# Top-k threshold bisection: scaled totals from the tensor engine, with the step on the vector engine reduced to one clamp

A Trainium2 kernel in raw Bass, reviewed for correctness before it was run.

## The reference

~~~python
import numpy as np
import jax
import jax.numpy as jnp
def _softmax(x, axis=-1):
    return jax.nn.softmax(x, axis=axis)
def _gelu(x):
    return jax.nn.gelu(x, approximate=True)
def _silu(x):
    return jax.nn.silu(x)
def _sigmoid(x):
    return jax.nn.sigmoid(x)
def _layernorm(x, axis=-1, eps=1e-05):
    m = jnp.mean(x, axis=axis, keepdims=True)
    v = jnp.var(x, axis=axis, keepdims=True)
    return (x - m) / jnp.sqrt(v + eps)
def _scatter_add(tgt, idx, src, axis=0):
    return tgt.at[idx].add(src)
def _segment_sum(src, seg, n):
    return jax.ops.segment_sum(src, seg, n)
kernel_name = 'mk_cond_resid_d2_seqx_r4_352840'
def setup_inputs(seed: int=0):
    np.random.seed(seed)
    _w = jnp.asarray
    def _rec_inputs():
        import jax
        import jax.numpy as jnp
        _rk = jax.random.key(seed)
        x = 8.748e-05 + 1 * jax.random.normal(jax.random.fold_in(_rk, 1), (4, 512, 512), jnp.float32)
        _lenS = 512 - jax.random.randint(jax.random.fold_in(_rk, 7), (4,), 0, max(1, 512 // 4) + 1, jnp.int32)
        _lenS2 = 512 - jax.random.randint(jax.random.fold_in(_rk, 8), (4,), 0, max(1, 512 // 4) + 1, jnp.int32)
        fside_BxSx1_0 = -0.00499425 + 1.0058 * jax.random.normal(jax.random.fold_in(_rk, 11), (4, 512, 1), jnp.float32)
        cond_2048 = 0.00513981 + 1.0024 * jax.random.normal(jax.random.fold_in(_rk, 12), (4, 512), jnp.float32)
        return (x, fside_BxSx1_0, cond_2048)
    x, fside_BxSx1_0, cond_2048 = _rec_inputs()
    def _L0_cond_setup():
        import jax, jax.numpy as jnp
        import numpy as np
        G, N, K = (16, 512, 5120)
        key = jax.random.key(seed)
        k1, k2, k3 = jax.random.split(key, 3)
        return {'emb_s': jax.random.normal(k1, (G, N, 1), dtype=jnp.float32), 'emb_t': jax.random.normal(k2, (G, 1, N), dtype=jnp.float32), 'attention_weights': jax.random.normal(k3, (G, N, N), dtype=jnp.float32), 'k': K}
    _L0_cond_all = _L0_cond_setup()
    _L0_cond_in = {k: v for k, v in _L0_cond_all.items() if k in ()}
    del _L0_cond_all
    def _L1_cond_setup():
        import jax, jax.numpy as jnp
        import numpy as np
        DIM = 512
        H = 16
        DH = 128
        INNER = H * DH
        MLP = 4 * DIM
        B, T = (2, 512)
        EPS = 1e-06
        def _ln(x):
            mu = jnp.mean(x, axis=-1, keepdims=True)
            var = jnp.var(x, axis=-1, keepdims=True)
            return (x - mu) * jax.lax.rsqrt(var + EPS)
        key = jax.random.key(seed)
        ks = jax.random.split(key, 12)
        s = 0.02
        return {'x': jax.random.normal(ks[0], (B, T, DIM), jnp.float32), 'timestep_embed': jax.random.normal(ks[1], (B, DIM), jnp.float32), 'ada_w': jax.random.normal(ks[2], (DIM, 6 * DIM), jnp.float32) * s, 'ada_b': jnp.zeros((6 * DIM,), jnp.float32), 'qkv_w': jax.random.normal(ks[3], (DIM, 3 * INNER), jnp.float32) * s, 'qkv_b': jnp.zeros((3 * INNER,), jnp.float32), 'out_w': jax.random.normal(ks[4], (INNER, DIM), jnp.float32) * s, 'out_b': jnp.zeros((DIM,), jnp.float32), 'ffn_w1': jax.random.normal(ks[5], (DIM, MLP), jnp.float32) * s, 'ffn_b1': jnp.zeros((MLP,), jnp.float32), 'ffn_w2': jax.random.normal(ks[6], (MLP, DIM), jnp.float32) * s, 'ffn_b2': jnp.zeros((DIM,), jnp.float32)}
    _L1_cond_all = _L1_cond_setup()
    _L1_cond_in = {k: v for k, v in _L1_cond_all.items() if k in ('ada_w', 'ada_b', 'qkv_w', 'qkv_b', 'out_w', 'out_b', 'ffn_w1', 'ffn_b1', 'ffn_w2', 'ffn_b2')}
    del _L1_cond_all
    return {'x': x, 'fside_BxSx1_0': fside_BxSx1_0, 'cond_2048': cond_2048, 'L1_cond_ada_w': _L1_cond_in['ada_w'], 'L1_cond_ada_b': _L1_cond_in['ada_b'], 'L1_cond_qkv_w': _L1_cond_in['qkv_w'], 'L1_cond_qkv_b': _L1_cond_in['qkv_b'], 'L1_cond_out_w': _L1_cond_in['out_w'], 'L1_cond_out_b': _L1_cond_in['out_b'], 'L1_cond_ffn_w1': _L1_cond_in['ffn_w1'], 'L1_cond_ffn_b1': _L1_cond_in['ffn_b1'], 'L1_cond_ffn_w2': _L1_cond_in['ffn_w2'], 'L1_cond_ffn_b2': _L1_cond_in['ffn_b2']}
def reference(x, fside_BxSx1_0, cond_2048, L1_cond_ada_w, L1_cond_ada_b, L1_cond_qkv_w, L1_cond_qkv_b, L1_cond_out_w, L1_cond_out_b, L1_cond_ffn_w1, L1_cond_ffn_b1, L1_cond_ffn_w2, L1_cond_ffn_b2):
    import jax
    import jax.numpy as jnp
    def _L0_cond_ref(emb_s, emb_t, attention_weights, k):
        import jax, jax.numpy as jnp
        import numpy as np
        G, N, K = (16, 512, 5120)
        g, n = (emb_s.shape[0], emb_s.shape[1])
        adj = emb_s * emb_t
        att = jax.nn.softmax(attention_weights, axis=-1) * (1.0 / np.sqrt(n).astype(np.float32))
        adj = adj * att
        diag = jnp.arange(n)
        adj = adj.at[:, diag, diag].set(-jnp.inf)
        flat = adj.reshape(g, n * n)
        _, idx = jax.lax.top_k(flat, k)
        rows = jnp.arange(g)[:, None]
        out = jnp.zeros((g, n * n), dtype=adj.dtype).at[rows, idx].set(1.0)
        return out.reshape(g, n, n)
    def _L1_cond_ref(x, timestep_embed, ada_w, ada_b, qkv_w, qkv_b, out_w, out_b, ffn_w1, ffn_b1, ffn_w2, ffn_b2):
        import jax, jax.numpy as jnp
        import numpy as np
        DIM = 512
        H = 16
        DH = 128
        INNER = H * DH
        MLP = 4 * DIM
        B, T = (2, 512)
        EPS = 1e-06
        def _ln(x):
            mu = jnp.mean(x, axis=-1, keepdims=True)
            var = jnp.var(x, axis=-1, keepdims=True)
            return (x - mu) * jax.lax.rsqrt(var + EPS)
        Bc, Tc, D = x.shape
        ada = (timestep_embed @ ada_w + ada_b)[:, None, :]
        shift1, scale1, gate1, shift2, scale2, gate2 = jnp.split(ada, 6, axis=-1)
        x1 = _ln(x) * (1.0 + scale1) + shift1
        qkv = (x1 @ qkv_w + qkv_b).reshape(Bc, Tc, 3, H, DH)
        q, k, v = (qkv[:, :, 0], qkv[:, :, 1], qkv[:, :, 2])
        scale = DH ** (-0.5)
        attn = jnp.einsum('bthd,bshd->bhts', q, k) * scale
        attn = jax.nn.softmax(attn, axis=-1)
        attn_out = jnp.einsum('bhts,bshd->bthd', attn, v).reshape(Bc, Tc, INNER)
        attn_out = attn_out @ out_w + out_b
        x = x + gate1 * attn_out
        x2 = _ln(x) * (1.0 + scale2) + shift2
        h = jax.nn.gelu(x2 @ ffn_w1 + ffn_b1, approximate=False)
        x = x + gate2 * (h @ ffn_w2 + ffn_b2)
        return x
    x = x + _L0_cond_ref(fside_BxSx1_0, cond_2048[:, None, :], x, 5120)
    x = x + _L1_cond_ref(x, cond_2048, L1_cond_ada_w, L1_cond_ada_b, L1_cond_qkv_w, L1_cond_qkv_b, L1_cond_out_w, L1_cond_out_b, L1_cond_ffn_w1, L1_cond_ffn_b1, L1_cond_ffn_w2, L1_cond_ffn_b2)
    return x
_drawn_inputs = setup_inputs
def setup_inputs(seed=0):
    import zlib
    import numpy as np
    out = dict(_drawn_inputs(seed))
    spreads = {'L1_cond_ada_b': (0.0, 0.363),
     'L1_cond_qkv_b': (0.0, 0.385),
     'L1_cond_out_b': (0.0, 0.359),
     'L1_cond_ffn_b1': (0.0, 0.672),
     'L1_cond_ffn_b2': (0.0, 0.361)}
    factors = {}
    for name, (base, spread) in spreads.items():
        noise = np.random.default_rng([zlib.crc32(name.encode()), seed]).standard_normal(out[name].shape)
        drawn = base * np.exp(spread * noise) if base else spread * noise
        out[name] = jnp.asarray(drawn.astype(out[name].dtype))
    for name, factor in factors.items():
        out[name] = (out[name] * factor).astype(out[name].dtype)
    return out
~~~

## The kernel before

This version passed the check below.

Parts that the change does not touch are left out, as marked.

~~~python
from contextlib import ExitStack
import numpy as np
import concourse.bass as bass
from concourse import mybir
F32 = mybir.dt.float32
F32R = mybir.dt.float32r
I32 = mybir.dt.int32
U16 = mybir.dt.uint16
BF16 = mybir.dt.bfloat16
F16 = mybir.dt.float16
ALU = mybir.AluOpType
ACT = mybir.ActivationFunctionType
AX = mybir.AxisListType
P = 128
B, T, D = 4, 512, 512
H, DH = 16, 128
F = 2048
KTOP = 5120
EPS = 1e-6
SCALE = DH ** -0.5
C = D // P
NT = T // P
KC = F // P
HALF = 1024
QUAD = 4
NHALF = 48
NQKV = 24
NUNIT = 12
STEPS = 32
LEVEL = 16
NCOUNT = T * T // P // 2
EXACT = "counts up to 2048 are exact in float16"
FIRST_TOTAL = 5
HEAD_STEPS = H - FIRST_TOTAL
ROWS = (slice(0, T // 2), slice(T // 2, T))
Y_PIECES = C + 1
LNS = 3
BANKS = {"out": (7, 4, 5, 6, 7), "mlp_out": (4, 5, 6, 7)}
TOP_BIT = float(1 << (LEVEL - 1))
COLS = {}
_at = 0
for _name, _n in (("bq", H), ("bk", H), ("bv", H), ("ob", C), ("b1", KC), ("b2", C),
                  ("ada_b", 6 * C), ("s", B * NT), ("cond", C * B)):
    COLS[_name] = (_at, _at + _n)
    _at += _n
NCOLS = _at
def bisection_slots():
    places = [("out", u, r) for u in range(1, 4) for r in range(4)][2:-4]
    places += [("mlp_in", u, r) for u in range(4) for r in range(4) if (u or r == 3) and (u < 3 or r)]
    places += [("mlp_out", u, r) for u in range(4) for r in range(4)]
    del places[LEVEL - HEAD_STEPS]
    return {place: HEAD_STEPS + n for n, place in enumerate(places[:STEPS - HEAD_STEPS])}
SLOTS = bisection_slots()
RANK_SLOT = ("mlp_out", 1, 1)
LN1_SLOT = ("mlp_out", 3, 1)
ADA_STEP = 8
def places():
    place = {}
# ... lines 59 to 77 left out
PLACE = places()
PLACES = [(region, half) for region in range(2) for half in range(2)]
# ... lines 80 to 85 left out
TURN, USES = turns()
def is_first(b):
    return isinstance(b, int) and b == 0
def block_kernel(nc, x, cond, weights, ada_w, cols, out):
    ctx = ExitStack()
    with ctx:
        here = [(nc.sbuf_base + 31) // 32 * 32]
        def at(name, shape, dt, offset):
            return nc.alloc_sbuf_tensor_at(name, shape, dt, offset=offset)
        def room(nbytes):
            offset = here[0]
            here[0] += (nbytes + 31) // 32 * 32
            assert here[0] <= nc.sbuf_usable_end, here[0]
            return offset
        def new(name, shape, dt):
            n = 4 if dt in (F32, F32R, I32) else 2
            for s in shape[1:]:
                n *= s
            return at(name, shape, dt, room(n))
        xm = new("xm", [P, NT, D], F32)
        adj = new("adj", [P, NT, D], F32)
# ... lines 107 to 113 left out
        act_at = room(2 * KC * T * 4)
        act = at("act", [P, 2, KC, T], F32R, act_at)
        adaw = at("adaw", [P, C, 6 * D], F32, act_at)
        prob_at = room(NT * T * 4)
        prob = at("prob", [P, NT, T], F32, prob_at)
        xr = at("xr", [P, NT, D], F32, prob_at)
        pt_at = room(2 * NT * T * 4)
        probT = at("probT", [P, 2, NT, T], F32R, pt_at)
        low = at("low", [P, NT * T], F32, pt_at)
        eqm = at("eqm", [P, NT * T], BF16, pt_at + NT * T * 4)
        gtm = at("gtm", [P, NT * T], BF16, pt_at + NT * T * 6)
        v_at = room(2 * 2 * NT * T * 4)
        v = at("v", [P, 2, 2, NT, QUAD * DH], F32R, v_at)
        yT = at("yT", [P, C, T], F32, v_at)
        z = at("z", [P, NT, D], F32, v_at + 8192)
        x2 = at("x2", [P, NT, D], F32, v_at + 16384)
        tmp = at("tmp", [P, 4, T], F32, v_at + 24576)
        tb = new("tb", [P, T], F32)
        flip = tb[:, :].bitcast(I32)
        passed_v = tb[:, :].bitcast(BF16)
        passed_s = new("passed_s", [P, NCOUNT], BF16)
        small = new("small", [P, NCOLS], F32)
        ident = new("ident", [P, P], F32)
        ones = new("ones", [P, P], F16)
        minus_half = new("minus_half", [P, P], F16)
        before = new("before", [P, P], F16)
        ada = new("ada", [P, 6 * C, B], F32)
        ada1 = new("ada1", [P, 2 * C], F32)
        ada2 = new("ada2", [P, 4 * C], F32)
        scur = new("scur", [P, NT], F32)
        rowmax = new("rowmax", [P, NT], F32)
        nbias = new("nbias", [P, NT], F32)
        nxmax = new("nxmax", [P, NT], F32)
        nxsum = new("nxsum", [P, NT], F32)
        rowsum = new("rowsum", [P, NT], F32)
        rinv = new("rinv", [P, NT], F32)
        stats = new("stats", [P, NT, 2, 6], F32)
        meanvar = new("meanvar", [P, NT, 2], F32)
        var = new("var", [P, NT], F32)
        std = new("std", [P, NT], F32)
        rstd = new("rstd", [P, NT], F32)
        newt = new("newt", [P, NT], F32)
        cand = new("cand", [P, 1], F32)
        step_up = new("step_up", [P, 1], F32)
        cnt_v = new("cnt_v", [P, 1], F16)
        cnt_s = new("cnt_s", [P, 1], F16)
        n_gt = new("n_gt", [P, 1], F16)
        n_eq = new("n_eq", [P, 1], F16)
        need = new("need", [P, 1], F32)
        table = new("table", [P, 1], F32)
        rank0 = new("rank0", [P, 1], F32)
        def col(name, i):
            return small[:, COLS[name][0] + i:COLS[name][0] + i + 1]
        scratch = nc.dram_tensor("split_weights", (NHALF, P, 2, HALF), F32, kind="Internal").ap()
        bank = [ctx.enter_context(nc.psum_tensor(f"bank{i}", [P, 512], F32)) for i in range(8)]
        def total(step):
            return bank[6 if step < HEAD_STEPS else 3]
        def sem(name):
            return ctx.enter_context(nc.semaphore(name))
        small_in, ada_in, xn_in, tb_in = sem("small_in"), sem("ada_in"), sem("xn_in"), sem("tb_in")
        xr_in = sem("xr_in")
        raw_in = [sem("raw_in0"), sem("raw_in1")]
        ident_zero, consts_ready = sem("ident_zero"), sem("consts_ready")
        w_hi, w_ready = sem("w_hi"), sem("w_ready")
        w_saved = {place: sem(f"w_saved{place[0]}{place[1]}") for place in PLACES}
# ... lines 179 to 201 left out
        STORE_CREDIT = 16
# ... lines 203 to 220 left out
        def _(sp):
# ... lines 222 to 268 left out
            def first_sequence():
# ... lines 270 to 278 left out
                for place in PLACES:
                    sp.wait_ge(w_saved[place], 16 * USES[place])
            def sequence(b, last=False):
                load_v(b, 0)
                load_qk(b, 0)
# ... lines 284 to 302 left out
            for place in PLACES:
                sp.sem_inc(w_in[place], 16 * USES[place])
            sp.dma_start(small[:, :], cols).then_inc(small_in, 16)
            load_x(0)
            for c in range(C):
                sp.dma_start(adaw[:, c, :], ada_w[c * P:(c + 1) * P, :]).then_inc(ada_in, 16)
            load_x_again(0)
            first_sequence()
            with sp.Fori(1, B - 1) as b:
                sequence(b)
            sequence(B - 1, last=True)
            store(B - 1)
            sp.wait_ge(out_stored, 16 * B + STORE_CREDIT)
        @block.gpsimd
        def _(pool):
            minus_inf = pool.to_reg(float("-inf"))
            nc.gpsimd.memset(ident[:, :], 0.0).then_inc(ident_zero, 1)
            nc.gpsimd.memset(ones[:, :], 1.0).then_inc(ident_zero, 1)
            nc.gpsimd.memset(minus_half[:, :], -0.5).then_inc(consts_ready, 1)
            pool.wait_ge(ident_zero, 2)
            nc.gpsimd.affine_select(out=ident[:, :], in_=ident[:, :], compare_op=ALU.not_equal, fill=1.0,
                                    base=0, pattern=[[-1, P]], channel_multiplier=1).then_inc(consts_ready, 1)
            nc.gpsimd.affine_select(out=before[:, :], in_=ones[:, :], compare_op=ALU.is_gt, fill=0.0,
                                    base=0, pattern=[[1, P]], channel_multiplier=-1).then_inc(consts_ready, 1)
            def clear_diagonal(t):
                wait_apart(pool, adj_ready, t + 1)
                nc.gpsimd.affine_select(out=adj[:, :, :], in_=adj[:, :, :], compare_op=ALU.not_equal,
                                        fill=minus_inf, base=0, pattern=[[-1, NT], [1, T]],
                                        channel_multiplier=-NT).then_inc(diag_done, 1)
            def split_lo(n):
                region, half = PLACE[n]
                span = slice(half * HALF, (half + 1) * HALF)
                pool.wait_ge(w_hi, n + 1)
                nc.gpsimd.tensor_tensor(w[:, region, 1, span], wraw[:, n % 2, :],
                                        w[:, region, 0, span].bitcast(F32), ALU.subtract)\
                    .then_inc(w_ready, 1)
            def add_greater(t):
                pool.wait_ge(xr_in, t * 16 + 16)
                x_rows = xr[:, :, :].rearrange("p i d -> p (i d)")
                pool.wait_ge(ties_counted, t + 1)
                nc.gpsimd.tensor_tensor(x_rows, x_rows, gtm[:, :], ALU.add).then_inc(x_gt_ready, 1)
            def first_sequence():
                for n in range(NHALF):
# ... lines 346 to 357 left out
        def _(act_e):
            def topk_exp(t):
                for i in range(NT):
                    act_e.wait_ge(xmax_ready, t * NT + (i + 1))
                    ins = nc.scalar.activation(adj[:, i, :], adj[:, i, :], ACT.Exp, bias=nxmax[:, i:i + 1],
                                               accum_out=nxsum[:, i:i + 1])
                ins.then_inc(xexp_done, 1)
            def topk_count(t, step):
                src = keys16[:, NCOUNT:, 1] if step < LEVEL else low[:, NCOUNT:]
                act_e.wait_ge(cand_ready, t * STEPS + (step + 1))
                with nc.allow_low_precision(reason=EXACT):
                    nc.scalar.activation(passed_s[:, :], src, ACT.Sign, bias=cand[:, :], scale=-1.0,
                                         accum_out=cnt_s[:, :]).then_inc(counted_s, 1)
            def ln_root(k, lo=0, hi=NT):
                act_e.wait_ge(var_ready, k + 1)
                nc.scalar.activation(std[:, lo:hi], var[:, lo:hi], ACT.Sqrt).then_inc(std_ready, 1)
            def ln_hi(k, shift, scale1, rows=slice(0, T)):
                for c in range(C):
                    act_e.wait_ge(zt_done, k * C + (c + 1))
                    nc.scalar.activation(tmp[:, c, rows], bank[c][:, rows], ACT.Identity,
                                         bias=shift[:, c:c + 1], scale=scale1[:, c:c + 1]).then_inc(xt_full, 1)
                    nc.scalar.activation(xT[:, 0, c, rows], bank[c][:, rows], ACT.Identity,
                                         bias=shift[:, c:c + 1], scale=scale1[:, c:c + 1]).then_inc(xt_hi, 1)
            def split_hi(b, n, freed, count):
                if not is_first(b):
                    return
                region, half = PLACE[n]
                act_e.wait_ge(freed, count)
                if TURN[n]:
                    act_e.wait_ge(w_saved[PLACE[n]], 16 * TURN[n])
                act_e.wait_ge(raw_in[n % 2], 16 * (n // 2 + 1))
                nc.scalar.copy(w[:, region, 0, half * HALF:(half + 1) * HALF], wraw[:, n % 2, :])\
                    .then_inc(w_hi, 1)
# ... lines 391 to 414 left out
            def v_part(b, idx):
                act_e.wait_ge(v_done, b * H + (idx + 1))
                if idx == QUAD:
                    act_e.wait_ge(out_stored, b * 16 + STORE_CREDIT)
                bk = bank[4 + idx] if idx < 4 else bank[7]
                nc.scalar.copy(v[:, (idx // 4) % 2, 0, idx % 4, :], bk[:, :]).then_inc(v_hi, 1)
            def qk_part(b, h):
                act_e.wait_ge(q_done, b * H + (h + 1))
                nc.scalar.activation(qk[:, 0, 0, :], bank[4 if h else 1][:, :], ACT.Identity,
                                     bias=col("bq", h))\
                    .then_inc(q_hi, 1)
                act_e.wait_ge(k_done, b * H + (h + 1))
                nc.scalar.activation(qk[:, 1, 0, :], bank[5 if h else 2][:, :], ACT.Identity,
                                     bias=col("bk", h))\
                    .then_inc(k_hi, 1)
            def head(b, h, last):
                for i in range(NT):
                    if h == 0 and i == 1:
                        split_v(b, 1, 1)
                    act_e.wait_ge(nbias_ready, b * (H * NT) + (h * NT + i + 1))
                    nc.scalar.activation(prob[:, i, :], bank[i][:, :], ACT.Exp, bias=nbias[:, i:i + 1],
                                         scale=SCALE, accum_out=rowsum[:, i:i + 1]).then_inc(exp_done, 1)
# ... lines 437 to 442 left out
                for j in range(NT):
                    act_e.wait_ge(pt_done, b * (H * NT) + (h * NT + j + 1))
                    nc.scalar.copy(probT[:, 0, j, :], bank[j][:, :]).then_inc(pt_hi, 1)
                if FIRST_TOTAL <= h + 1 and not last:
# ... lines 447 to 451 left out
                refill(b, h, 0)
                act_e.wait_ge(pv_done, b * H + (h + 1))
                nc.scalar.activation(act[:, 0, h, :], bank[6][:, :], ACT.Identity, bias=col("bv", h))\
                    .then_inc(o_hi, 1)
                refill(b, h, 1)
            def refill(b, h, half):
                if h in (3, 7):
                    split_v(b, h // QUAD + 2, half)
                elif h == 11:
                    split_unit(b, 0, half)
            def sequence(b, last=False):
                split_qk(b, 0)
                split_qk(b, 1)
# ... lines 465 to 491 left out
                for f in range(KC):
                    next_count(("mlp_in", f // 4, f % 4))
                    act_e.wait_ge(f_done, b * KC + (f + 1))
                    if f >= 4:
                        act_e.wait_ge(h_lo, b * KC + (f - 3))
                    nc.scalar.activation(tmp[:, f % 4, :], bank[4 + f % 4][:, :], ACT.Gelu,
                                         bias=col("b1", f)).then_inc(g_done, 1)
                    nc.scalar.activation(act[:, 0, f, :], bank[4 + f % 4][:, :], ACT.Gelu,
                                         bias=col("b1", f)).then_inc(h_hi, 1)
                    if f % 4 == 3:
                        split_unit(b, 6 + f // 4, 0)
                    elif f % 4 == 1 and f > 4:
                        split_unit(b, 5 + f // 4, 1)
                for u in range(4):
                    for r in range(4):
                        next_count(("mlp_out", u, r))
                        if r == 1 and u < 3:
                            split_unit(b, 9 + u, 1)
                        elif r == 3 and u < 2:
                            split_unit(b, 10 + u, 0)
                            if u == 1 and not last:
                                ln_root(b * LNS + LNS)
                        elif not last and (u, r) in ((2, 3), (3, 1)):
                            split_v(b + 1, 0, u - 2)
                if not last:
                    ln_hi(b * LNS + LNS, ada1[:, 0:C], ada1[:, C:2 * C])
            act_e.wait_ge(small_in, 16)
            act_e.wait_ge(consts_ready, 3)
            topk_exp(0)
            for step in range(STEPS):
                topk_count(0, step)
            split_v(0, 0)
            ln_root(0)
            ln_hi(0, ada1[:, 0:C], ada1[:, C:2 * C])
            sequence(0)
            with act_e.Fori(1, B - 1) as b:
                sequence(b)
            sequence(B - 1, last=True)
        @block.vector
        def _(dve):
            V = nc.vector
            def count(t, step):
                src = keys16[:, :NCOUNT, 1] if step < LEVEL else low[:, :NCOUNT]
                with nc.allow_low_precision(reason=EXACT):
                    V.tensor_scalar(passed_v, src, cand[:, :], None, op0=ALU.is_ge, op1=ALU.add,
                                    accum_out=cnt_v[:, :]).then_inc(counted_v, 1)
            def start_level(t, step):
                V.memset(cand[:, :], TOP_BIT - 0.5).then_inc(cand_ready, 1)
                dve.drain()
                count(t, step)
            def topk_rowmax(t):
                dve.wait_ge(xn_in, t * 16 + 16)
                for i in range(NT):
                    V.tensor_reduce(nxmax[:, i:i + 1], adj[:, i, :], AX.X, ALU.max, negate=True)\
                        .then_inc(xmax_ready, 1)
                if isinstance(t, int):
                    dve.wait_ge(small_in, 16)
                src = small[:, COLS["s"][0]:COLS["s"][1]].rearrange("p (b i) -> p b i", b=B)
                V.tensor_copy(scur[:, :], src[:, t, :] if isinstance(t, int) else
                              src[:, bass.ds(t, 1), :].rearrange("p a i -> p (a i)"))
            def topk_softmax(t):
                dve.wait_ge(xexp_done, t + 1)
                V.reciprocal(rinv[:, :], nxsum[:, :])
                dve.drain()
                for i in range(NT):
                    V.tensor_scalar(adj[:, i, :], adj[:, i, :], rinv[:, i:i + 1], float(np.float32(T ** -0.5)),
                                    ALU.mult, ALU.mult)
            def topk_adj(t):
                dve.drain()
                dve.wait_ge(tb_in, t * 16 + 16)
                for i in range(NT):
                    ins = V.scalar_tensor_tensor(adj[:, i, :], tb[:, :], scur[:, i:i + 1], adj[:, i, :],
                                                 ALU.mult, ALU.mult)
                ins.then_inc(adj_ready, 1)
            def topk_keys(t, lo, hi):
                if lo == 0:
                    dve.wait_ge(diag_done, t + 1)
                for i in range(lo, hi):
                    part = keys[:, i * T:(i + 1) * T]
                    V.tensor_scalar(flip, part, 31, -(1 << 31), ALU.arith_shift_right, ALU.bitwise_or)
                    dve.drain()
                    V.tensor_tensor(part, part, flip, ALU.bitwise_xor)
                    dve.drain()
            def topk_step(t, step):
                topk_move(t, step)
                if step % LEVEL != LEVEL - 1:
                    count(t, step + 1)
            def topk_move(t, step):
                dve.wait_ge(total_ready, t * STEPS + (step + 1))
                bit = TOP_BIT / (1 << step % LEVEL)
                V.tensor_scalar(step_up[:, :], total(step)[:, 0:1], float(KTOP - P * NCOUNT // 2) - 0.5, bit,
                                ALU.is_gt, ALU.mult)
                dve.drain()
                move = V.scalar_tensor_tensor(cand[:, :], step_up[:, :], -bit / 2, cand[:, :], ALU.add, ALU.add)
                if step % LEVEL != LEVEL - 1:
                    move.then_inc(cand_ready, 1)
                dve.drain()
                if step == LEVEL - 1:
                    V.tensor_scalar(low[:, :], keys16[:, :, 1], cand[:, :], float(1 << 17),
                                    ALU.subtract, ALU.mult)
                    dve.drain()
                    V.tensor_tensor(low[:, :], low[:, :], keys16[:, :, 0], ALU.add)
                    dve.drain()
                    start_level(t, step + 1)
                elif step == STEPS - 1:
                    with nc.allow_low_precision(reason=EXACT):
                        V.tensor_scalar(eqm[:, :], low[:, :], cand[:, :], None, op0=ALU.is_equal, op1=ALU.add,
                                        accum_out=n_eq[:, :])
                        V.tensor_scalar(gtm[:, :], low[:, :], cand[:, :], None, op0=ALU.is_gt, op1=ALU.add,
                                        accum_out=n_gt[:, :]).then_inc(ties_counted, 1)
            def topk_mask(t):
                dve.wait_ge(ranks_ready, t + 1)
                V.tensor_scalar(need[:, :], bank[3][:, 0:1], -1.0, float(KTOP), ALU.mult, ALU.add)
                V.tensor_copy(rank0[:, :], bank[3][:, 1:2])
                dve.drain()
                V.tensor_tensor_scan(rank, eqm[:, :], eqm[:, :], rank0[:, :], ALU.add, ALU.max)
                dve.drain()
                V.scalar_tensor_tensor(eqm[:, :], rank, need[:, :], eqm[:, :], ALU.is_le, ALU.mult)
                dve.drain()
                dve.wait_ge(x_gt_ready, t + 1)
                V.tensor_tensor(xm[:, :, :].rearrange("p i d -> p (i d)"),
                                xr[:, :, :].rearrange("p i d -> p (i d)"), eqm[:, :], ALU.add)\
                    .then_inc(xm_ready, 1)
                dve.drain()
            def row_stats(src, part, lo, hi, tiles=range(NT)):
                for i in tiles:
                    V.bn_stats(stats[:, i, part, :], src[:, i, lo:hi])
            def normalise(k, src, parts, lo=0, hi=NT):
                dve.drain()
                for i in range(lo, hi):
                    V.bn_aggr(meanvar[:, i, :], stats[:, i, 0:parts, :].rearrange("p a s -> p (a s)"))
                dve.drain()
                V.tensor_scalar(var[:, lo:hi], meanvar[:, lo:hi, 1], EPS, None, ALU.add).then_inc(var_ready, 1)
                dve.wait_ge(std_ready, k + 1)
                V.reciprocal(rstd[:, lo:hi], std[:, lo:hi])
# ... lines 627 to 633 left out
                for i in range(lo, hi):
                    V.tensor_scalar(z[:, i, :], src[:, i, :], meanvar[:, i, 0:1], rstd[:, i:i + 1],
                                    ALU.subtract, ALU.mult).then_inc(z_ready, 1)
            def modulate_lo(k, rows=slice(0, T)):
                for c in range(C):
# ... lines 639 to 698 left out
            def gate(gated, u, bias, gates, bk, rows=slice(0, T)):
                V.tensor_scalar(yT[:, u, rows], bk[:, rows], col(bias, u), gates[:, u:u + 1],
                                ALU.add, ALU.mult).then_inc(gated, 1)
            def hidden_lo(b, f):
                dve.wait_ge(h_hi, b * KC + (f + 1))
                V.tensor_tensor(act[:, 1, f, :], tmp[:, f % 4, :], act[:, 0, f, :].bitcast(F32),
                                ALU.subtract).then_inc(h_lo, 1)
            def sequence(b, last=False):
                src = ada[:, 2 * C:6 * C, b] if isinstance(b, int) else \
                    ada[:, 2 * C:6 * C, bass.ds(b, 1)].rearrange("p c a -> p (c a)")
# ... lines 709 to 760 left out
                V.tensor_tensor(x2[:, :, :].rearrange("p i d -> p (i d)"),
                                x2[:, :, :].rearrange("p i d -> p (i d)"),
                                xm[:, :, :].rearrange("p i d -> p (i d)"), ALU.add)
                for f in range(KC):
                    step_at(("mlp_in", f // 4, f % 4))
# ... lines 766 to 777 left out
                            mlp_add(2).then_inc(y2_added, 1)
                        if not last and ("mlp_out", u, r) == RANK_SLOT:
                            topk_mask(b + 1)
                            next_modulation(b + 1)
                            row_stats(xm, 0, 0, D)
                            normalise(b * LNS + LNS, xm, 1)
                if not last:
                    modulate_lo(b * LNS + LNS)
                mlp_gate(3)
                mlp_add(3).then_inc(out_ready, 1)
            def next_modulation(t):
                src = ada[:, 0:2 * C, t] if isinstance(t, int) else \
                    ada[:, 0:2 * C, bass.ds(t, 1)].rearrange("p c a -> p (c a)")
                V.tensor_copy(ada1[:, :], src)
            topk_rowmax(0)
            topk_softmax(0)
            topk_adj(0)
            topk_keys(0, 0, NT)
            start_level(0, 0)
            for step in range(STEPS):
                topk_step(0, step)
            dve.wait_ge(ada_done, 1)
            ada_b = small[:, COLS["ada_b"][0]:COLS["ada_b"][1]]
            V.tensor_tensor(ada[:, :, :], bank[0][:, 0:6 * C * B].rearrange("p (m b) -> p m b", b=B),
                            ada_b.unsqueeze(2).to_broadcast([P, 6 * C, B]), ALU.add)
            dve.drain()
            for part in (1, 4):
                V.tensor_scalar(ada[:, part * C:(part + 1) * C, :], ada[:, part * C:(part + 1) * C, :],
                                1.0, None, ALU.add)
            dve.drain()
            next_modulation(0)
            topk_mask(0)
            row_stats(xm, 0, 0, D)
            normalise(0, xm, 1)
            modulate_lo(0)
            V.memset(newt[:, :], 0.0).then_inc(o_lo, 1)
            sequence(0)
            with dve.Fori(1, B - 1) as b:
                sequence(b)
            sequence(B - 1, last=True)
        @block.tensor
        def _(pe):
            def mm3(dst, w_hi_ap, w_lo_ap, x_hi_ap, x_lo_ap, first, last):
                pe.matmul(dst, w_hi_ap, x_hi_ap, start=first, stop=False)
                pe.matmul(dst, w_hi_ap, x_lo_ap, start=False, stop=False)
                return pe.matmul(dst, w_lo_ap, x_hi_ap, start=False, stop=last)
            def take_total(t, step):
                pe.wait_ge(counted_v, t * STEPS + (step + 1))
                pe.wait_ge(counted_s, t * STEPS + (step + 1))
                pe.matmul(total(step)[:, 0:1], ones[:, :], cnt_v[:, :], start=True, stop=False)
                pe.matmul(total(step)[:, 0:1], minus_half[:, :], cnt_s[:, :], start=False, stop=True)\
                    .then_inc(total_ready, 1)
            def take_ranks(t):
                pe.wait_ge(ties_counted, t + 1)
                pe.matmul(bank[3][:, 0:1], ones[:, :], n_gt[:, :], start=True, stop=True)
                pe.matmul(bank[3][:, 1:2], before[:, :], n_eq[:, :], start=True, stop=True)\
                    .then_inc(ranks_ready, 1)
            def transpose_z(k, tiles=range(NT), chunks=range(C)):
                for i in tiles:
                    pe.wait_ge(z_ready, k * NT + (i + 1))
                    for c in chunks:
                        ins = pe.transpose(bank[c][:, i * P:(i + 1) * P], z[:, i, c * P:(c + 1) * P], ident[:, :])
                        if i == tiles[-1]:
                            ins.then_inc(zt_done, 1)
            def v_mm(bk, m, c):
                part, rows = slice(c * T, (c + 1) * T), slice(m * P, (m + 1) * P)
                return mm3(bk[:, :], xT[:, 0, c, rows], xT[:, 1, c, rows], w[:, 0, 0, part], w[:, 0, 1, part],
                           c == 0, c == C - 1)
            def first_v_tiles(b):
                for c in range(C):
# ... lines 848 to 850 left out
                    for m in range(NT - 1):
                        ins = v_mm(bank[4 + m], m, c)
                        if c == C - 1:
                            ins.then_inc(v_done, 1)
            def v_tile(b, idx):
                q, m = idx // 4, idx % 4
                if idx >= QUAD:
                    pe.wait_ge(v_lo, b * H + idx)
                for c in range(C):
                    if m == 0 and c % 2 == 0:
                        w_wait(pe, b, v_half(q, c // 2))
                    ins = v_mm(bank[7], m, c)
                ins.then_inc(v_done, 1)
            def qk_proj(b, h):
                w_wait(pe, b, qk_half(h))
                for which, done in ((0, q_done), (1, k_done)):
# ... lines 867 to 869 left out
                    for c in range(C):
                        part = slice((h % 2) * HALF + c * 2 * P + which * P, (h % 2) * HALF + c * 2 * P + which * P + P)
                        ins = mm3(bk[:, :], w[:, 1, 0, part], w[:, 1, 1, part], xT[:, 0, c, :], xT[:, 1, c, :],
                                  c == 0, c == C - 1)
                    ins.then_inc(done, 1)
            def head(b, h, last):
                pe.wait_ge(q_lo, b * H + (h + 1))
                pe.wait_ge(k_lo, b * H + (h + 1))
                for i in range(NT):
                    rows = slice(i * P, (i + 1) * P)
                    mm3(bank[i][:, :], qk[:, 0, 0, rows], qk[:, 0, 1, rows], qk[:, 1, 0, :], qk[:, 1, 1, :],
                        True, True).then_inc(scores, 1)
                step = h - FIRST_TOTAL
                if 0 <= step < HEAD_STEPS and not last:
# ... lines 884 to 891 left out
                for j in range(NT):
                    for i in range(NT):
                        ins = pe.transpose(bank[j][:, i * P:(i + 1) * P], prob[:, i, j * P:(j + 1) * P], ident[:, :])
                    ins.then_inc(pt_done, 1)
                if h + QUAD < H:
                    v_tile(b, h + QUAD)
# ... lines 898 to 907 left out
                for j in range(NT):
                    pe.wait_ge(pt_lo, b * (H * NT) + (h * NT + j + 1))
                    part = slice(m * P, (m + 1) * P)
                    ins = mm3(bank[6][:, :], v[:, q % 2, 0, j, part], v[:, q % 2, 1, j, part],
                              probT[:, 0, j, :], probT[:, 1, j, :], j == 0, j == NT - 1)
                ins.then_inc(pv_done, 1)
            def transpose_back(b, u, gated, back, tiles=range(NT), half=0):
                per = Y_PIECES if gated is y_gated else C
                pe.wait_ge(gated, b * per + (u + 1 + half))
                for i in tiles:
                    ins = pe.transpose(bank[u][:, i * P:(i + 1) * P], yT[:, u, i * P:(i + 1) * P], ident[:, :])
                ins.then_inc(back, 1)
            def wide(b, phase, u, lo, hi, done, rows=slice(0, T), half=0):
                unit = (0 if phase == "out" else 8) + u
                for kc in range(lo, hi):
# ... lines 923 to 933 left out
                    if kc == KC - 1:
                        ins.then_inc(done, 1)
            def between(b, place, last):
                if last:
# ... lines 938 to 945 left out
            def mlp_in(b, last):
# ... lines 947 to 951 left out
                for half in range(2):
                    if half:
                        transpose_z(b * 2 + 1, range(NT // 2, NT))
                    for c in range(C):
# ... lines 956 to 958 left out
                        for f in range(4):
                            ins = mm(f, c, ROWS[half])
                            if half and c == C - 1:
                                ins.then_inc(f_done, 1)
                between(b, ("mlp_in", 0, 3), last)
                for f in range(4, KC):
                    pe.wait_ge(h_hi, b * KC + (f - 3))
                    for c in range(C):
                        if f % 4 == 0 and c % 2 == 0:
                            w_wait(pe, b, unit_half(4 + f // 4, c // 2))
                        ins = mm(f, c)
                    ins.then_inc(f_done, 1)
                    between(b, ("mlp_in", f // 4, f % 4), last)
            def sequence(b, last=False):
                first_v_tiles(b)
                qk_proj(b, 0)
# ... lines 975 to 992 left out
                transpose_z(b * 2 + 1, range(0, NT // 2), range(0, C - 1))
                transpose_back(b, 3, y_gated, y_back, range(NT // 2, NT), 1)
                pe.wait_ge(y_added, b + 1)
                transpose_z(b * 2 + 1, range(0, NT // 2), range(C - 1, C))
                mlp_in(b, last)
                for u in range(4):
                    for r in range(4):
                        wide(b, "mlp_out", u, 4 * r, 4 * r + 4, y2_done)
                        if (u, r) == (1, 2):
                            transpose_back(b, 0, y2_gated, y2_back)
                        elif (u, r) == (3, 0):
                            transpose_back(b, 1, y2_gated, y2_back)
                            transpose_back(b, 2, y2_gated, y2_back)
                        between(b, ("mlp_out", u, r), last)
                if not last:
                    pe.wait_ge(xt_lo, b * (LNS * C) + (LNS + 1) * C)
                transpose_back(b, 3, y2_gated, y2_back)
            pe.sem_inc(y2_done, Y2_CREDIT)
            pe.wait_ge(consts_ready, 3)
            c0 = COLS["cond"][0]
            for step in range(STEPS):
                take_total(0, step)
                if step == ADA_STEP:
                    pe.wait_ge(small_in, 16)
                    pe.wait_ge(ada_in, 16 * C)
                if step >= ADA_STEP:
                    m = step - ADA_STEP
                    for c in range(C):
                        ins = pe.matmul(bank[0][:, m * B:(m + 1) * B], adaw[:, c, m * P:(m + 1) * P],
                                        small[:, c0 + c * B:c0 + (c + 1) * B], start=c == 0, stop=c == C - 1)
            ins.then_inc(ada_done, 1)
            take_ranks(0)
            transpose_z(0)
            sequence(0)
            with pe.Fori(1, B - 1) as b:
                sequence(b)
            sequence(B - 1, last=True)
def _half_units(qkv_w, out_w, w1, w2):
    n = H * DH
# ... lines 1032 to 1049 left out
def kernel(x, fside_BxSx1_0, cond_2048, L1_cond_ada_w, L1_cond_ada_b, L1_cond_qkv_w, L1_cond_qkv_b,
# ... lines 1051 to 1067 left out
    args = [nc.dram_tensor(name, a.shape, mybir.dt.from_np(a.dtype), kind="ExternalInput").ap()
            for name, a in arrays.items()]
    out = nc.dram_tensor("out", (B, T, D), F32, kind="ExternalOutput").ap()
# ... lines 1071 to 1073 left out
~~~

## The change

Each bisection step used two dependent vector instructions and a drain to turn the summed count into the next candidate. The change has the tensor engine add a constant offset and scale the sum by 2^17, so that the total is far above or far below zero. One `tensor_scalar` with max and min then clamps it to the two possible next candidates. These are computed ahead of time in `span`, and the offset matmul is issued before the counts arrive, so both leave the critical path.

~~~diff
--- before.py
+++ after.py
@@ -36,8 +36,11 @@
 Y_PIECES = C + 1
 LNS = 3
 BANKS = {"out": (7, 4, 5, 6, 7), "mlp_out": (4, 5, 6, 7)}
 TOP_BIT = float(1 << (LEVEL - 1))
+BIG = float(1 << (LEVEL + 1))
+SHORT = P * NCOUNT // 2 - KTOP + 0.5
+CONSTS = 6
 COLS = {}
 _at = 0
 for _name, _n in (("bq", H), ("bk", H), ("bv", H), ("ob", C), ("b1", KC), ("b2", C),
                   ("ada_b", 6 * C), ("s", B * NT), ("cond", C * B)):
@@ -134,9 +137,8 @@
         passed_s = new("passed_s", [P, NCOUNT], BF16)
         small = new("small", [P, NCOLS], F32)
         ident = new("ident", [P, P], F32)
         ones = new("ones", [P, P], F16)
-        minus_half = new("minus_half", [P, P], F16)
         before = new("before", [P, P], F16)
         ada = new("ada", [P, 6 * C, B], F32)
         ada1 = new("ada1", [P, 2 * C], F32)
         ada2 = new("ada2", [P, 4 * C], F32)
@@ -153,9 +155,13 @@
         std = new("std", [P, NT], F32)
         rstd = new("rstd", [P, NT], F32)
         newt = new("newt", [P, NT], F32)
         cand = new("cand", [P, 1], F32)
-        step_up = new("step_up", [P, 1], F32)
+        span = new("span", [P, 2], F32)
+        reach = new("reach", [P, 2 * LEVEL], F32)
+        big = new("big", [P, P], BF16)
+        minus_half_big = new("minus_half_big", [P, P], BF16)
+        offset = new("offset", [P, 1], F16)
         cnt_v = new("cnt_v", [P, 1], F16)
         cnt_s = new("cnt_s", [P, 1], F16)
         n_gt = new("n_gt", [P, 1], F16)
         n_eq = new("n_eq", [P, 1], F16)
@@ -317,9 +323,17 @@
         def _(pool):
             minus_inf = pool.to_reg(float("-inf"))
             nc.gpsimd.memset(ident[:, :], 0.0).then_inc(ident_zero, 1)
             nc.gpsimd.memset(ones[:, :], 1.0).then_inc(ident_zero, 1)
-            nc.gpsimd.memset(minus_half[:, :], -0.5).then_inc(consts_ready, 1)
+            nc.gpsimd.memset(big[:, :], BIG).then_inc(consts_ready, 1)
+            nc.gpsimd.memset(minus_half_big[:, :], -BIG / 2).then_inc(consts_ready, 1)
+            nc.gpsimd.memset(offset[:, :], float(SHORT // P))
+            nc.gpsimd.memset(offset[0:1, :], SHORT - SHORT // P * (P - 1)).then_inc(consts_ready, 1)
+            for step in range(LEVEL):
+                far = TOP_BIT / (1 << step) / 2
+                nc.gpsimd.memset(reach[:, 2 * step:2 * step + 1], -far)
+                ins = nc.gpsimd.memset(reach[:, 2 * step + 1:2 * step + 2], far)
+            ins.then_inc(consts_ready, 1)
             pool.wait_ge(ident_zero, 2)
             nc.gpsimd.affine_select(out=ident[:, :], in_=ident[:, :], compare_op=ALU.not_equal, fill=1.0,
                                     base=0, pattern=[[-1, P]], channel_multiplier=1).then_inc(consts_ready, 1)
             nc.gpsimd.affine_select(out=before[:, :], in_=ones[:, :], compare_op=ALU.is_gt, fill=0.0,
@@ -515,9 +529,9 @@
                             split_v(b + 1, 0, u - 2)
                 if not last:
                     ln_hi(b * LNS + LNS, ada1[:, 0:C], ada1[:, C:2 * C])
             act_e.wait_ge(small_in, 16)
-            act_e.wait_ge(consts_ready, 3)
+            act_e.wait_ge(consts_ready, CONSTS)
             topk_exp(0)
             for step in range(STEPS):
                 topk_count(0, step)
             split_v(0, 0)
@@ -534,8 +548,11 @@
                 src = keys16[:, :NCOUNT, 1] if step < LEVEL else low[:, :NCOUNT]
                 with nc.allow_low_precision(reason=EXACT):
                     V.tensor_scalar(passed_v, src, cand[:, :], None, op0=ALU.is_ge, op1=ALU.add,
                                     accum_out=cnt_v[:, :]).then_inc(counted_v, 1)
+                at = 2 * (step % LEVEL)
+                V.tensor_scalar(span[:, :], reach[:, at:at + 2], cand[:, :], None, ALU.add)
+                dve.drain()
             def start_level(t, step):
                 V.memset(cand[:, :], TOP_BIT - 0.5).then_inc(cand_ready, 1)
                 dve.drain()
                 count(t, step)
@@ -577,13 +594,10 @@
                 if step % LEVEL != LEVEL - 1:
                     count(t, step + 1)
             def topk_move(t, step):
                 dve.wait_ge(total_ready, t * STEPS + (step + 1))
-                bit = TOP_BIT / (1 << step % LEVEL)
-                V.tensor_scalar(step_up[:, :], total(step)[:, 0:1], float(KTOP - P * NCOUNT // 2) - 0.5, bit,
-                                ALU.is_gt, ALU.mult)
-                dve.drain()
-                move = V.scalar_tensor_tensor(cand[:, :], step_up[:, :], -bit / 2, cand[:, :], ALU.add, ALU.add)
+                move = V.tensor_scalar(cand[:, :], total(step)[:, 0:1], span[:, 0:1], span[:, 1:2],
+                                       ALU.max, ALU.min)
                 if step % LEVEL != LEVEL - 1:
                     move.then_inc(cand_ready, 1)
                 dve.drain()
                 if step == LEVEL - 1:
@@ -792,8 +806,9 @@
             topk_rowmax(0)
             topk_softmax(0)
             topk_adj(0)
             topk_keys(0, 0, NT)
+            dve.wait_ge(consts_ready, CONSTS)
             start_level(0, 0)
             for step in range(STEPS):
                 topk_step(0, step)
             dve.wait_ge(ada_done, 1)
@@ -821,12 +836,13 @@
                 pe.matmul(dst, w_hi_ap, x_hi_ap, start=first, stop=False)
                 pe.matmul(dst, w_hi_ap, x_lo_ap, start=False, stop=False)
                 return pe.matmul(dst, w_lo_ap, x_hi_ap, start=False, stop=last)
             def take_total(t, step):
+                pe.matmul(total(step)[:, 0:1], big[:, :], offset[:, :], start=True, stop=False)
                 pe.wait_ge(counted_v, t * STEPS + (step + 1))
                 pe.wait_ge(counted_s, t * STEPS + (step + 1))
-                pe.matmul(total(step)[:, 0:1], ones[:, :], cnt_v[:, :], start=True, stop=False)
-                pe.matmul(total(step)[:, 0:1], minus_half[:, :], cnt_s[:, :], start=False, stop=True)\
+                pe.matmul(total(step)[:, 0:1], big[:, :], cnt_v[:, :], start=False, stop=False)
+                pe.matmul(total(step)[:, 0:1], minus_half_big[:, :], cnt_s[:, :], start=False, stop=True)\
                     .then_inc(total_ready, 1)
             def take_ranks(t):
                 pe.wait_ge(ties_counted, t + 1)
                 pe.matmul(bank[3][:, 0:1], ones[:, :], n_gt[:, :], start=True, stop=True)
@@ -1007,9 +1023,9 @@
                 if not last:
                     pe.wait_ge(xt_lo, b * (LNS * C) + (LNS + 1) * C)
                 transpose_back(b, 3, y2_gated, y2_back)
             pe.sem_inc(y2_done, Y2_CREDIT)
-            pe.wait_ge(consts_ready, 3)
+            pe.wait_ge(consts_ready, CONSTS)
             c0 = COLS["cond"][0]
             for step in range(STEPS):
                 take_total(0, step)
                 if step == ADA_STEP:
~~~

## The check

The check is the build for the chip, then a run in the instruction-level simulator with its race detector on. The run must end, and the outputs must be finite and agree with the reference within bounds. The ways it can end:

A. it passes
B. a data race: two accesses to the same memory (SBUF, PSUM or DRAM) that nothing orders, a PSUM bank conflict among them
C. a semaphore race: a wait that different increments can meet, or an increment or clear that is not ordered with a wait and can change what the wait sees
D. deadlock or hang: instructions wait on each other for ever, whether the build finds the cycle, the simulator stops, or the run times out
E. NaN or inf turns up in an output or on the way
F. wrong values: finite, but they differ from the reference by more than the check allows
G. a read of memory that was never written or still holds another tile's data, or an access out of bounds
H. the build refuses the kernel: no space, an operand or instruction that the hardware rules do not allow, or a check of the builder such as low-precision accumulation
I. the chip stops the program with an error

## The review, before the run

**PSUM totals (least trust).** `total(step)` returns `bank[6 if step < HEAD_STEPS else 3]`, with HEAD_STEPS = 11, and column 0 is always used. Steps 0 to 10 therefore share one PSUM column, and steps 11 to 31 share another.

The writer is `take_total` on PE. The reader is `topk_move` on DVE, after `dve.wait_ge(total_ready, t * STEPS + (step + 1))`.

In the old code the first write of step s+1 came after `pe.wait_ge(counted_v, ...)`. DVE runs `count(t, step + 1)` only after `topk_move(t, step)` has read the total, so that wait also protected the read.

The new code places `pe.matmul(total(step)[:, 0:1], big[:, :], offset[:, :], start=True, stop=False)` above both waits. In the prologue, `for step in range(STEPS): take_total(0, step)` has no other wait between steps 0 and 1:
- PE finishes step 0 and raises `total_ready` to 1.
- PE goes straight on to overwrite `bank[6][:, 0:1]` for step 1.
- DVE, released by the same increment, is reading `bank[6][:, 0:1]`.

Nothing orders that read and that write. They also meet in the same bank and quadrants, which the Trainium skill's PSUM page describes as a collision. If PE wins, DVE sees only 2^17 × 60416.5, which is always positive, so every step would move up. Two alternating columns would not remove the bank conflict; the matmul needs a wait on the read, or another bank.

**Semaphore counts.** `consts_ready` gets `big`, `minus_half_big`, the second `offset` memset, the last `reach` memset and two `affine_select`s. That is 6 = CONSTS. ACT, DVE and PE all wait for 6, and DVE does so before its first read of `reach`. `cand_ready`, `counted_v`, `counted_s` and `total_ready` keep one increment per step, so no deadlock is visible.

**Pool memsets.** `offset[0:1, :]` overwrites part of the preceding memset with no wait. Both writes to partition 0 come from the same core in program order. The unmarked `reach` memsets precede the marked one. This is a smaller doubt than the PSUM one.

**`cand` and `span` on DVE.** `count` reads `cand`, writes `span`, then drains, and `topk_move` reads `span` after that drain. A drain follows the `cand` write before the next `count`. ACT's read of `cand` is covered by `counted_s` through `total_ready`. Safe.

**Numerics.**
- NCOUNT = 1024 and SHORT = 65536 − 5120 + 0.5 = 60416.5. The offset is 472 on 127 partitions and 472.5 on one, exact in float16, and sums to 60416.5.
- The scaled total is 2^17 × (count − 5120 + 0.5), so its magnitude is at least 65536.
- Candidates stay within 0 to 65535, so the clamp always picks the correct end.
- 2^17 and −2^16 are exact in bfloat16. The sums are multiples of 2^16 below 2^36 and fit float32.
- Candidates are half-integers while counting, so Sign never returns zero and every `cnt_s` is even.
- `far` equals the old `bit / 2`, and `step % LEVEL` selects the right pair at both levels.

**Build.** The matmuls mix bfloat16 weights with float16 moving data; neither is fp32, so this is probably accepted. The new small tiles add 704 bytes per partition and the removed ones free 288, a net 416. From visible sizes and index ranges the total is about 212,450 bytes, against roughly 212,992 usable. It is tight but likely fits.

**Uninitialised reads.** `big`, `minus_half_big`, `offset` and `reach` are fully written before use. The offset matmul has `start=True`, so the accumulation begins cleanly.

Chances: A 3%, B 84%, C 1%, D 1%, E 1%, F 2%, G 1%, H 6%, I 1%.

Forecast: B

## The result

The version failed with a data race.

~~~text
RaceCondition: Single-core race (core 0)
WRITE(offset_95) without proper synchronization with prior op WRITE(offset_95) which is Pool instruction #9, but this WRITE is only synchronized with Pool instructions through #4.
Prior Instruction I-714 :  PL Memset out=[dt.float16@offset_95_set:[[1, 128], [1, 1]]] mode=Const constant=24416 
Current Instruction I-715 :  PL Memset out=[dt.float16@offset_95_set:[[1, 1], [1, 1]]] mode=Const constant=24418  update:S[consts_ready]++1
~~~

## The repair

A later version passed the same check. Against the failing version:

~~~diff
--- before.py
+++ after.py
@@ -321,18 +321,19 @@
             sp.wait_ge(out_stored, 16 * B + STORE_CREDIT)
         @block.gpsimd
         def _(pool):
             minus_inf = pool.to_reg(float("-inf"))
             nc.gpsimd.memset(ident[:, :], 0.0).then_inc(ident_zero, 1)
             nc.gpsimd.memset(ones[:, :], 1.0).then_inc(ident_zero, 1)
             nc.gpsimd.memset(big[:, :], BIG).then_inc(consts_ready, 1)
             nc.gpsimd.memset(minus_half_big[:, :], -BIG / 2).then_inc(consts_ready, 1)
             nc.gpsimd.memset(offset[:, :], float(SHORT // P))
+            pool.drain()
             nc.gpsimd.memset(offset[0:1, :], SHORT - SHORT // P * (P - 1)).then_inc(consts_ready, 1)
             for step in range(LEVEL):
                 far = TOP_BIT / (1 << step) / 2
                 nc.gpsimd.memset(reach[:, 2 * step:2 * step + 1], -far)
                 ins = nc.gpsimd.memset(reach[:, 2 * step + 1:2 * step + 2], far)
             ins.then_inc(consts_ready, 1)
             pool.wait_ge(ident_zero, 2)
             nc.gpsimd.affine_select(out=ident[:, :], in_=ident[:, :], compare_op=ALU.not_equal, fill=1.0,
                                     base=0, pattern=[[-1, P]], channel_multiplier=1).then_inc(consts_ready, 1)
@@ -831,21 +832,21 @@
                 sequence(b)
             sequence(B - 1, last=True)
         @block.tensor
         def _(pe):
             def mm3(dst, w_hi_ap, w_lo_ap, x_hi_ap, x_lo_ap, first, last):
                 pe.matmul(dst, w_hi_ap, x_hi_ap, start=first, stop=False)
                 pe.matmul(dst, w_hi_ap, x_lo_ap, start=False, stop=False)
                 return pe.matmul(dst, w_lo_ap, x_hi_ap, start=False, stop=last)
             def take_total(t, step):
-                pe.matmul(total(step)[:, 0:1], big[:, :], offset[:, :], start=True, stop=False)
                 pe.wait_ge(counted_v, t * STEPS + (step + 1))
                 pe.wait_ge(counted_s, t * STEPS + (step + 1))
+                pe.matmul(total(step)[:, 0:1], big[:, :], offset[:, :], start=True, stop=False)
                 pe.matmul(total(step)[:, 0:1], big[:, :], cnt_v[:, :], start=False, stop=False)
                 pe.matmul(total(step)[:, 0:1], minus_half_big[:, :], cnt_s[:, :], start=False, stop=True)\
                     .then_inc(total_ready, 1)
             def take_ranks(t):
                 pe.wait_ge(ties_counted, t + 1)
                 pe.matmul(bank[3][:, 0:1], ones[:, :], n_gt[:, :], start=True, stop=True)
                 pe.matmul(bank[3][:, 1:2], before[:, :], n_eq[:, :], start=True, stop=True)\
                     .then_inc(ranks_ready, 1)
             def transpose_z(k, tiles=range(NT), chunks=range(C)):
~~~

## Which parts matter

Each of these was run through the same check:

- only the part of the repair at lines 330 to 330 (from `nc.gpsimd.memset(offset[0:1, :], SHORT - SHORT // P * (P - 1)).then_in`) of the failing version: failed with a data race ("PsumBankConflict: PSUM bank conflict (core 0): DVE READ(bank6) and the earlier PE WRITE(bank6) both use PSUM bank 6, partitions 0-31, and nothing orders them: the earlier instruction is PE instruction #4 and engine DVE is only synchronized with PE instructions through #3. Two engines may not access one 2048-byte PSUM bank within the same 32-partition quadrant at the same time, reads included and whether or not their bytes overlap (here partitions 0-127 on PE and 0-127 on DVE): the bank is one single-ported RAM per partition and the hardware does not arbi")
- only the part of the repair at lines 840 to 843 (from `pe.matmul(total(step)[:, 0:1], big[:, :], offset[:, :], start=True, st`) of the failing version: failed with a data race, as before

## Why

The failing version holds two independent races. The tool stopped at the one in the constant setup on Pool.

**The reported race.** These lines stand next to each other:

`nc.gpsimd.memset(offset[:, :], float(SHORT // P))`
`nc.gpsimd.memset(offset[0:1, :], SHORT - SHORT // P * (P - 1)).then_inc(consts_ready, 1)`

The first writes `offset` on partitions 0 to 127. The second writes partition 0 again, so the two overlap there. The first increments no semaphore, and no wait or drain separates them. The tool counts the first as Pool instruction #9 and finds the second synchronized with Pool only through #4. How it numbers the instructions before them is not shown.

The constants in the message fit. As float16 bit patterns, 24416 is 472 and 24418 is 472.5. The value on partition 0 matters: 127 × 472 + 472.5 = 60416.5, which is SHORT. If the first memset landed last, the sum would be 60416 and the half that breaks a tie at exactly KTOP would be lost. A count of 5120 would then step down where it should step up.

`pool.drain()` between the two memsets removes this race. It makes Pool idle before the second write, so it is a real ordering.

**The race behind it.** With only that drain added, the check failed with `PsumBankConflict` on bank 6. In `take_total` the line

`pe.matmul(total(step)[:, 0:1], big[:, :], offset[:, :], start=True, stop=False)`

stands above `pe.wait_ge(counted_v, ...)` and `pe.wait_ge(counted_s, ...)`. A step has three matmuls, and only the third raises `total_ready`. DVE waits for that increment in `topk_move` and then reads `total(step)[:, 0:1]`. In the prologue loop nothing stops PE between step 0 and step 1, so its next matmul writes the same bank while DVE may be reading it. The message's "PE instruction #4", with DVE synchronized through #3, fits if the matmuls are counted from 1: three for step 0, and the fourth is the offset matmul of step 1.

Moving the offset matmul below the two waits removes this. `counted_v` for step s+1 comes from `count(t, step + 1)`, which DVE issues after the `tensor_scalar` in `topk_move(t, step)` has read the total and after a `dve.drain()`. At the end of the first level the same path runs through `start_level`. The total has therefore been read before the next step's `take_total` writes the bank. This too is a cure, at the price of the early issue that the change wanted.

**Both parts are needed.** The drain alone failed on bank 6. The move alone failed with a data race as before. Together they passed. The `reach` memsets, the raised CONSTS waits, the clamp and the bfloat16 scaling remain in the version that passed.

The runs do not show whether the early matmul also conflicts in the later trips through `head` and `between`, whose bodies are partly left out.

## On a chip

For the two memsets no harm on a chip is shown: partition 0 belongs to one Q7 core, and the Trainium skill's GPSIMD Engine Reference has each core take up the next instruction when its own share is done, but it does not say that unwaited writes of one core land in order. The hidden PSUM race is harmful if the accesses overlap: the Trainium skill's PSUM page says such a collision raises an error with status 1004 and mostly returns wrong data to the reader, so the bisection could step the wrong way.

## The review in hindsight

The letter was right. The main argument, that nothing orders the offset matmul after the read by DVE because it precedes the `counted_v` wait, was confirmed by the run with only the drain added.

The fault reported first was another one, and the review saw it and ranked it low: "Both writes to partition 0 come from the same core in program order. ... This is a smaller doubt than the PSUM one." That gave weight to program order on Pool as an ordering between two overlapping writes, which the check did not accept here.

The kernel itself hints at this. A few lines further down, `pool.wait_ge(ident_zero, 2)` makes Pool wait on its own memsets before `affine_select` rewrites `ident`. DVE likewise puts `dve.drain()` between dependent instructions. The new pair has neither, so it should have been listed as a second race. The review's proposed remedy, a wait on the read or another bank, would on its own have left the check failing.

## What to carry to other kernels

When a constant tile is filled and then patched in part, treat the two writes as a dependency even on one engine, and look for a drain or a semaphore wait between them. When an instruction is hoisted above a wait, ask what else that wait protected: here it also kept the next step's matmul off a PSUM bank that DVE was still reading. One race report does not clear the rest of a change, since each half of this repair alone still failed.
